# A change to a kernel

A Trainium2 kernel in Tile. Each change is traced through the code before it is run; then its result is given, and at the end why.

## The inputs

From the reference program:

~~~python
kernel_name = 'mk_flamingo_gated_d1_seqx_r4_b375f2'
~~~

The reference program's inputs, by name, type and shape:

~~~text
x: float32 [4, 512, 512]
ctx_1024: float32 [4, 512, 256]
g_xattn: float32 [1]
g_ffn: float32 [1]
L0_xattn_in_proj_w: float32 [512, 256]
L0_xattn_conv_w: float32 [512, 4]
L0_xattn_conv_b: float32 [512]
L0_xattn_x_proj_w: float32 [48, 512]
L0_xattn_dt_proj_w: float32 [512, 16]
L0_xattn_dt_proj_b: float32 [512]
L0_xattn_A_log: float32 [512, 16]
L0_xattn_D: float32 [512]
L0_ffn_W1: float32 [7, 512, 512]
L0_ffn_Wg: float32 [7, 512, 512]
L0_ffn_W2: float32 [7, 512, 512]
L0_ffn_Ws1: float32 [512, 512]
L0_ffn_Wsg: float32 [512, 512]
L0_ffn_Ws2: float32 [512, 512]
L0_ffn_gate_w: float32 [512, 7]
L0_ffn_gate_b: float32 [7]
L0_ffn_biases: float32 [7]
~~~

## The kernel

This version passes the check below. Parts that the changes do not touch are left out, as marked.

~~~python
from contextlib import ExitStack
import concourse.bass as bass
import concourse.tile as tile
from concourse import mybir
from concourse.bass import ts
from concourse.masks import make_identity
from concourse._compat import with_exitstack
F32 = mybir.dt.float32
AF = mybir.ActivationFunctionType
ALU = mybir.AluOpType
AX = mybir.AxisListType
PSUM = bass.MemoryType.PSUM
DRAM = bass.MemoryType.DRAM
P = 128
NS = 16
DR = 16
DCONV = 4
NE = 7
TOPK = 3
EPS = 1e-5
NG = 2
I32 = mybir.dt.int32
CW, CB, DTB, DD, AL = 0, 4, 5, 6, 7
NPAR = 7 + NS
NW = NE + 1
# ... lines 26 to 45 left out
):
    nc = tc.nc
    B, L, D = x.shape
    NC = D // P
    NK = ctxT.shape[1] // P
    NX = DR + 2 * NS
    CHUNKS = [(b, 0, NC) for b in range(B)]
    n_full = lambda nt: nt * TOPK + 1
    n_slot = lambda nt: (nt * P * TOPK + NE * (P - 1)) // P
    NSLOT = n_slot(NC)
    const = ctx.enter_context(tc.tile_pool(name="const", bufs=1))
    one = ctx.enter_context(tc.tile_pool(name="one", bufs=1))
    two = ctx.enter_context(tc.tile_pool(name="two", bufs=2))
    store = ctx.enter_context(tc.tile_pool(name="store", bufs=1, space=DRAM))
    wpool = ctx.enter_context(tc.tile_pool(name="weights", bufs=2))
    small = ctx.enter_context(tc.tile_pool(name="small", bufs=2))
    dram = ctx.enter_context(tc.tile_pool(name="dram", bufs=2, space=DRAM))
    ps_h = ctx.enter_context(tc.tile_pool(name="ps_h", bufs=1, space=PSUM))
    ps_o = ctx.enter_context(tc.tile_pool(name="ps_o", bufs=1, space=PSUM))
    ps_t = ctx.enter_context(tc.tile_pool(name="ps_t", bufs=2, space=PSUM))
    ps_s = ctx.enter_context(tc.tile_pool(name="ps_s", bufs=1, space=PSUM))
    ps_a = ctx.enter_context(tc.tile_pool(name="ps_a", bufs=2, space=PSUM))
    ctx.enter_context(tc.manual_schedule())
    in_w = const.tile([P, NK, D], F32, tag="in_w", name="in_w")
    nc.sync.dma_start(in_w, in_wT.rearrange("(k p) e -> p k e", p=P))
    homes = [const.tile([P, NC, L], F32, tag=f"home{k}", name=f"home{k}") for k in range(5)]
    def load_ctx(b):
        if b == 1:
            cT = homes[4][:, 0:NK, :]
        else:
            cT = one.tile([P, NK, L], F32, tag="cT", name=f"cT_{b}")
        nc.sync.dma_start(cT, ctxT[b].rearrange("(k p) l -> p k l", p=P))
        return cT
    def load_x(b):
        xx = two.tile([P, NC, D], F32, tag="xx", name=f"xx_{b}")
        nc.sync.dma_start(xx, x[b].rearrange("(c p) d -> p c d", p=P))
        return xx
    ctxs, xxs = {0: load_ctx(0)}, {}
    pr = const.tile([P, NC, NPAR], F32, tag="pr", name="pr")
    nc.sync.dma_start(pr, par)
    x_w = const.tile([P, NC, NX], F32, tag="x_w", name="x_w")
    nc.sync.dma_start(x_w, x_wT.rearrange("(c p) k -> p c k", p=P))
    dt_w = const.tile([DR, D], F32, tag="dt_w", name="dt_w")
    nc.sync.dma_start(dt_w, dt_wT)
    gs = const.tile([P, 2], F32, tag="gs", name="gs")
    nc.sync.dma_start(gs, g.to_broadcast([P, 2]))
    ctxs[1] = load_ctx(1)
    xxs[0] = load_x(0)
    gw = const.tile([P, NC, NE], F32, tag="gw", name="gw")
    nc.sync.dma_start(gw, gate_w.rearrange("(c p) e -> p c e", p=P))
    gb = const.tile([NE, 1], F32, tag="gb", name="gb")
    nc.sync.dma_start(gb, gate_bb[:, 0:NE].rearrange("o e -> e o"))
    bias = const.tile([P, NE], F32, tag="bias", name="bias")
    nc.sync.dma_start(bias, gate_bb[:, NE : 2 * NE].to_broadcast([P, NE]))
    between = const.tile([P, 1], F32, tag="between", name="between")
    mhalf = const.tile([P, NC], F32, tag="mhalf", name="mhalf")
    nc.gpsimd.memset(mhalf, -0.5)
    ident = const.tile([P, P], F32, tag="ident", name="ident")
    make_identity(nc, ident)
    tie = const.tile([P, NE, NE], F32, tag="tie", name="tie")
# ... lines 106 to 108 left out
    before = const.tile([P, P], F32, tag="before", name="before")
    nc.gpsimd.memset(before, 1.0)
    nc.gpsimd.affine_select(
        before, before, pattern=[[1, P]], compare_op=ALU.is_gt, fill=0.0, base=0, channel_multiplier=-1
    )
    every = const.tile([P, P], F32, tag="every", name="every")
    nc.gpsimd.memset(every, 1.0)
    full_at = const.tile([P, NC], F32, tag="full_at", name="full_at")
    nc.gpsimd.iota(full_at, pattern=[[P, NC]], base=0, channel_multiplier=0,
                   allow_small_or_imprecise_dtypes=True)
    slot_no = const.tile([P, NSLOT], F32, tag="slot_no", name="slot_no")
    nc.gpsimd.iota(slot_no, pattern=[[1, NSLOT]], base=0, channel_multiplier=0,
                   allow_small_or_imprecise_dtypes=True)
    choice = const.tile([P, TOPK], F32, tag="choice", name="choice")
    nc.gpsimd.iota(choice, pattern=[[1, TOPK]], base=0, channel_multiplier=0,
                   allow_small_or_imprecise_dtypes=True)
    xs = [store.tile([NSLOT * P, D + NW], F32, tag=f"xs{k}", name=f"xs{k}") for k in range(2)]
    acc = store.tile([P + B * L, D], F32, tag="acc", name="acc")
    empty = two.tile([P, D + NW], F32, tag="xt", bufs=4, name="empty")
# ... lines 128 to 130 left out
    expert_no = const.tile([P, NE], F32, tag="expert_no", name="expert_no")
    nc.gpsimd.iota(expert_no, pattern=[[1, NE]], base=0, channel_multiplier=0,
                   allow_small_or_imprecise_dtypes=True)
    def clear():
        nc.sync.dma_start(acc[0:P, :], empty[:, 0:D])
        for dst in xs:
            for i in range(0, NSLOT, 6):
                k = min(6, NSLOT - i)
                nc.sync.dma_start(
                    dst[i * P : (i + k) * P, :].rearrange("(i p) d -> p i d", p=P),
                    empty.unsqueeze(1).to_broadcast([P, k, D + NW]),
                )
                yield
    tg = const.tile([P, 2], F32, tag="tg", name="tg")
    nc.scalar.activation(tg, gs, AF.Tanh)
    a_neg = const.tile([P, NC, NS], F32, tag="a_neg", name="a_neg")
    nc.scalar.activation(a_neg, pr[:, :, AL : AL + NS], AF.Exp)
    nc.vector.tensor_scalar(a_neg, a_neg, -1.0, None, ALU.mult)
    ALL = ((ps_s, "s"), (ps_h, "p1"), (ps_t, "pt"), (ps_h, "p2"), (ps_t, "pt"), (ps_o, "po"))
    SOME = ((ps_s, "s"), (ps_t, "pt"), (ps_o, "po"), (ps_t, "pt"))
    banks = ALL
    n_spare = 0
    def spare(name):
        nonlocal n_spare
        n_spare += 1
        pool, tag = banks[n_spare % len(banks)]
        return pool.tile([P, L], F32, tag=tag, name=name)
    def stats(st, mv, xx, c):
        nc.vector.bn_stats(st[:, c, :], xx[:, c, :])
        nc.vector.bn_aggr(mv[:, c, :], st[:, c, :])
    def row_scale(mv, what):
        n = mv.shape[1]
        ve = small.tile([P, n], F32, tag="ve", name=f"ve_{what}")
        nc.vector.tensor_scalar(ve, mv[:, :, 1], EPS, None, ALU.add)
        rstd = small.tile([P, n], F32, tag=f"rstd{what[0]}", name=f"rstd_{what}")
        nc.gpsimd.tensor_tensor(rstd, ve, mhalf[:, 0:n], ALU.pow)
        return rstd
    class Layer:
        def __init__(self, b, u, delta, y):
            self.b, self.u, self.delta, self.y = b, u, delta, y
            self.pin, self.pdt, self.z, self.ln = {}, {}, {}, {}
            self.n_rest = self.n_soft = self.n_du = self.n_mul = 0
            self.bcs, self.hs = {}, {}
        def in_proj(self, c, bank=None):
            cT = ctxs[self.b]
            self.pin[c] = bank or spare(f"pin_{self.b}_{c}")
            for k in range(NK):
                nc.tensor.matmul(
                    self.pin[c], in_w[:, k, ts(c, P)], cT[:, k, :], start=(k == 0), stop=(k == NK - 1)
                )
        def conv(self, c):
            pin = self.pin.pop(c)
            xc = self.u[:, c, :]
            last = CW + DCONV - 1
            nc.scalar.activation(
                xc, pin, AF.Identity, bias=pr[:, c, CB : CB + 1], scale=pr[:, c, last : last + 1]
            )
            for k in range(1, DCONV):
                nc.vector.scalar_tensor_tensor(
                    xc[:, k:], pin[:, 0 : L - k], pr[:, c, last - k : last - k + 1], xc[:, k:],
                    ALU.mult, ALU.add,
                )
        def silu(self, c):
            nc.scalar.activation(self.u[:, c, :], self.u[:, c, :], AF.Silu)
        def x_proj(self):
            self.pxd = spare(f"pxd_{self.b}")
            for c in range(NC):
                nc.tensor.matmul(
                    self.pxd[:NX, :], x_w[:, c, :], self.u[:, c, :], start=(c == 0), stop=(c == NC - 1)
                )
        def rows_out(self):
            self.xd = one.tile([NX, L], F32, tag="xd", name=f"xd_{self.b}")
            nc.scalar.copy(self.xd, self.pxd[:NX, :])
            self.rows = dram.tile([2, NS, L], F32, tag="rows", name=f"rows_{self.b}")
            nc.scalar.dma_start(self.rows.rearrange("k n l -> (k n) l"), self.xd[DR:NX, :])
        def load_bc(self, g0):
            bc = two.tile([P, 2, NG, L], F32, tag="bc", name=f"bc_{self.b}_{g0}")
            nc.sync.dma_start(bc, self.rows[:, g0 : g0 + NG, :].partition_broadcast(P))
            self.bcs[g0] = bc
        def dt_proj(self, c):
            self.pdt[c] = spare(f"pdt_{self.b}_{c}")
            nc.tensor.matmul(self.pdt[c], dt_w[:, ts(c, P)], self.xd[0:DR, :], start=True, stop=True)
        def abs_relu(self, c, by_vector=False):
            dtb = pr[:, c, DTB : DTB + 1]
            self.z[c] = two.tile([P, L], F32, tag="z", bufs=NC, name=f"z_{self.b}_{c}")
            pdt = self.pdt.pop(c)
            nc.scalar.activation(self.delta[:, c, :], pdt, AF.Relu, bias=dtb)
            self.by_vector = by_vector
            if by_vector:
                nc.vector.scalar_tensor_tensor(
                    self.z[c], self.delta[:, c, :], 2.0, pdt, ALU.mult, ALU.subtract
                )
            else:
                nc.scalar.activation(self.z[c], pdt, AF.Abs, bias=dtb)
        def exp(self, c):
            bias = pr[:, c, DTB : DTB + 1] if self.by_vector else 0.0
            nc.scalar.activation(self.z[c], self.z[c], AF.Exp, scale=-1.0, bias=bias)
        def log(self, c, own):
            if own:
                self.ln[c] = two.tile([P, L], F32, tag="t", bufs=3, name=f"ln_{self.b}_{c}")
            else:
                self.ln[c] = self.y[:, c, :]
            nc.scalar.activation(self.ln[c], self.z[c], AF.Ln, bias=1.0)
        def rest_of_z(self, c):
            assert c == self.n_rest
            self.n_rest += 1
            z = self.z[c]
            w = two.tile([P, L], F32, tag="t", bufs=3, name=f"w_{self.b}_{c}")
            nc.vector.tensor_scalar(w, z, 1.0, None, ALU.add)
            nc.vector.scalar_tensor_tensor(z, w, 1.0, z, ALU.subtract, ALU.subtract)
        def soft(self, c):
            if self.n_rest == c:
                self.rest_of_z(c)
            assert c == self.n_soft
            self.n_soft += 1
            z, ln = self.z.pop(c), self.ln.pop(c)
            nc.vector.tensor_tensor(z, ln, z, ALU.subtract)
            nc.vector.tensor_tensor(self.delta[:, c, :], self.delta[:, c, :], z, ALU.add)
        def d_u(self, c):
            assert c == self.n_du
            self.n_du += 1
            nc.scalar.activation(self.y[:, c, :], self.u[:, c, :], AF.Copy, scale=pr[:, c, DD : DD + 1])
        def mul(self, c):
            assert c == self.n_mul
            self.n_mul += 1
            if self.n_du == c:
                self.d_u(c)
            nc.vector.tensor_tensor(self.u[:, c, :], self.u[:, c, :], self.delta[:, c, :], ALU.mult)
    layers = {0: Layer(0, homes[0], homes[1], homes[2]), 1: Layer(1, homes[3], homes[4], homes[1])}
    loop_done, shared_done = set(), set()
    later = []
    def flush():
        while later:
            later.pop(0)()
    def ahead(ly):
        for c in range(NC):
            ly.in_proj(c)
            yield 0.0
            ly.conv(c)
            later.append(lambda c=c: ly.silu(c))
            yield 2.3
        flush()
        yield 0.0
        yield from ahead_delta(ly)
        for c0 in range(0, NC, 2):
            for c in range(c0, c0 + 2):
                ly.log(c, own=True)
            yield 0.0
            for c in range(c0, c0 + 2):
                ly.soft(c)
                yield 2.5
    def ahead_delta(ly):
        ly.x_proj()
        yield 0.0
        ly.rows_out()
        yield 0.0
        for c in range(NC):
            if c > 0:
                ly.abs_relu(c - 1)
            ly.dt_proj(c)
            yield 0.0
        ly.abs_relu(NC - 1)
        for c in range(NC):
            ly.exp(c)
        yield 0.0
    def front():
# ... lines 297 to 314 left out
        l1.in_proj(2, ps_a.tile([P, L], F32, tag="da", name="pin_1_2"))
        l1.in_proj(3, ps_s.tile([P, L], F32, tag="s", name="pin_1_3"))
# ... lines 317 to 329 left out
    def norm_x(b, c=None):
        if b not in normed_x:
            st = small.tile([P, NC, 6], F32, tag="st", name=f"st_z_{b}")
            mv = small.tile([P, NC, 2], F32, tag="mvz", name=f"mv_z_{b}")
            normed_x[b] = [st, mv]
        st, mv = normed_x[b]
        for k in range(NC) if c is None else [c]:
            stats(st, mv, xxs[b], k)
        if c is None or c == NC - 1:
            normed_x[b] = mv, row_scale(mv, f"z_{b}")
    def silus_x(b):
        mv, rstd = normed_x.pop(b)
        nmr = small.tile([P, NC], F32, tag="nmr", name=f"nmr_{b}")
        nc.vector.scalar_tensor_tensor(nmr, mv[:, :, 0], -1.0, rstd, ALU.mult, ALU.mult)
        sz = one.tile([P, NC, D + NW], F32, tag="xn", name=f"sz_{b}")
        szs = [sz[:, k, 0:L] for k in range(NC)]
        def silu_x(k):
            nc.scalar.activation(
                szs[k], xxs[b][:, k, :], AF.Silu, bias=nmr[:, k : k + 1], scale=rstd[:, k : k + 1]
            )
# ... lines 350 to 352 left out
    def loop(b, sums):
        ly = layers[b]
        u, delta, y = ly.u, ly.delta, ly.y
        if b > 0 and b + 1 < B:
            layers[b + 1] = Layer(b + 1, layers[b - 1].u, layers[b - 1].y, layers[b].delta)
        nxt = layers.get(b + 1)
        todo = iter(())
        if b == 0:
            todo = ahead_delta(nxt)
        elif nxt is not None:
            todo = ahead(nxt)
        szs = None
        steps = [(g0, c) for g0 in range(0, NS, NG) for c in range(NC)]
        def gate(c):
            total = y[:, c, :] if sums is None else sums[c]
            nc.vector.tensor_tensor(y[:, c, :], total, szs[c], ALU.mult)
        def finish(n, h):
# ... lines 370 to 377 left out
            if sums is None:
                if b - 1 in shared_done:
                    cost += next(todo, 0.0)
                if nxt is not None and g0 + NG == NS and 0 < c <= nxt.n_du:
                    nxt.mul(c - 1)
                    cost += 0.7
# ... lines 384 to 396 left out
            return cost
        def ready(layer, n):
            g0, c = steps[n]
            cost = 0.0
            if g0 == 0 and layer.n_soft == c:
                layer.soft(c)
                cost += 1.4
            if g0 == 0 and layer.n_mul == c:
                layer.mul(c)
                cost += 0.7
            return cost
        def product(layer, n):
            g0, c = steps[n]
            h = two.tile([P, NG, L], F32, tag="h", name=f"h_{layer.b}_{g0}_{c}")
            nc.gpsimd.tensor_tensor(
                h, layer.bcs[g0][:, 0], layer.u[:, c, :].unsqueeze(1).to_broadcast([P, NG, L]), ALU.mult
            )
            layer.hs[n] = h
        def decay(n, j):
            g0, c = steps[n]
            da = ps_a.tile([P, L], F32, tag="da", name=f"da_{b}_{g0}_{c}_{j}")
            nc.scalar.activation(da, delta[:, c, :], AF.Exp, scale=a_neg[:, c, g0 + j : g0 + j + 1])
            return da
        last = len(steps) - 1
        h_before = None
        for n, (g0, c) in enumerate(steps):
# ... lines 423 to 425 left out
            if n not in ly.hs:
                cost += ready(ly, n)
                product(ly, n)
            das = []
            if b == 0:
                das = [decay(n, j) for j in range(NG)]
            if n < last:
                cost += ready(ly, n + 1)
            if sums is not None and g0 == 0:
                nc.tensor.matmul(sums[c], ident, y[:, c, :], start=True, stop=False)
            h = ly.hs.pop(n)
            for j in range(NG):
                da = das[j] if das else decay(n, j)
                nc.vector.tensor_tensor_scan(h[:, j, :], da, h[:, j, :], 0.0, ALU.mult, ALU.add)
            if n < last:
                product(ly, n + 1)
            elif nxt is not None and nxt.n_mul > 0:
                product(nxt, 0)
            if b == 0 and g0 == 0:
                if c == 0:
# ... lines 446 to 470 left out
        cost = finish(last, h_before)
        gate(NC - 1)
        if b == 0:
            cost += ready(nxt, 0)
            product(nxt, 0)
        loop_done.add(b)
        for d in todo:
            cost += d
        yield cost + (2.0 if sums is not None else 2.7)
    def ssm(sums):
        for b in range(B):
            yield from loop(b, sums if b == 0 else None)
    held, routed = {}, {}
    def post(q):
        b, t0, nt = CHUNKS[q]
        y, xx = layers[b].y, xxs[b]
        st = small.tile([P, nt, 6], F32, tag="st", name=f"st_f_{q}")
        mv = small.tile([P, nt, 2], F32, tag="mvf", name=f"mv_f_{q}")
        for t in range(nt):
            pt = spare(f"pt_{q}_{t}")
            for c in range(NC):
                nc.tensor.transpose(pt[:, ts(c, P)], y[:, c, ts(t0 + t, P)], ident)
            x_t = xx[:, t0 + t, :]
            nc.vector.scalar_tensor_tensor(x_t, pt, tg[:, 0:1], x_t, ALU.mult, ALU.add)
            nc.vector.bn_stats(st[:, t, :], x_t)
            nc.vector.bn_aggr(mv[:, t, :], st[:, t, :])
            yield 1.7, 1.7
        rstd = row_scale(mv, f"f_{q}")
        xnT = layers[b].u[:, :, 0 : nt * P]
        xns = one.tile([P, NC, D + NW], F32, tag="xn", name=f"xn_{q}")
        yield 1.5, 1.5, True
        for t in range(nt):
            xn = xns[:, t, 0:D]
            nc.vector.tensor_scalar(
                xn, xx[:, t0 + t, :], mv[:, t, 0:1], rstd[:, t : t + 1], ALU.subtract, ALU.mult
            )
            pn = spare(f"pn_{q}_{t}").rearrange("p (c q) -> p c q", c=NC)
            for c in range(NC):
                nc.tensor.transpose(pn[:, c, :], xn[:, ts(c, P)], ident)
            nc.scalar.copy(xnT[:, :, ts(t, P)], pn)
            yield 1.0, 1.0
        nc.gpsimd.iota(
            xns[:, 0:nt, D + NE], pattern=[[P, nt]], base=P + b * L + t0 * P, channel_multiplier=1,
            allow_small_or_imprecise_dtypes=True,
        )
        normed[q] = xnT, xns
    normed = {}
    def route(q):
        _, _, nt = CHUNKS[q]
        M, slots = nt * P, n_slot(nt)
        xnT, xns = normed.pop(q)
# ... lines 522 to 524 left out
        lg = two.tile([P, L], F32, tag="t", bufs=3, name=f"lg_{q}")
# ... lines 526 to 531 left out
        def tile_(name, shape):
            return small.tile([P, *shape], F32, tag=name, name=f"{name}_{q}")
        def over_t(ap):
            return ap.unsqueeze(1).to_broadcast([P, nt, NE])
        def over_e(ap):
            return ap.unsqueeze(2).to_broadcast([P, nt, NE])
# ... lines 538 to 540 left out
        nc.vector.tensor_tensor(pb, pg, over_e(s), ALU.subtract)
        nc.scalar.activation(pb, pb, AF.Exp)
        s2 = tile_("s2", [nt])
        nc.vector.tensor_reduce(s2, pb, AX.X, ALU.add)
        nc.vector.reciprocal(s2, s2)
        nc.vector.tensor_tensor(pb, pb, over_e(s2), ALU.mult)
# ... lines 547 to 552 left out
        be = bp.unsqueeze(3).to_broadcast(full)
# ... lines 554 to 592 left out
        tiles = tile_("tiles", [NE])
# ... lines 594 to 597 left out
        pos = tile_("pos", [nt, NE])
# ... lines 599 to 606 left out
        place = small.tile([P, nt, TOPK], I32, tag="place", name=f"place_{q}")
# ... lines 608 to 617 left out
        table = small.tile([P, slots + 1], I32, tag="table", name=f"table_{q}")
# ... lines 619 to 630 left out
    class Weights:
        def __init__(self, what, src):
            self.what, self.src, self.t = what, src, {}
        def load(self, k, into=None):
            t = into or wpool.tile([P, NC, D], F32, tag=f"w{k}", name=f"w{k}_{self.what}")
            nc.sync.dma_start(t, self.src(k))
            self.t[k] = t
    def shared_weights(q):
        return Weights(f"s{q}", lambda k: (ws1, wsg, ws2)[k].rearrange("(c p) h -> p c h", p=P))
    def tile_weights(q, i, table):
        e = nc.values_load(
            table[0:1, i : i + 1], engines=[mybir.EngineType.SP], min_val=0, max_val=NE - 1,
            skip_runtime_bounds_check_because="a count of comparisons, cut off at NE - 1",
        )
        return Weights(
            f"{q}_{i}", lambda k: (w1, wg, w2)[k][bass.ds(e, 1)].rearrange("o (c p) h -> p (o c) h", p=P)
        )
    def turn(src, what):
        pt = ps_t.tile([P, NC, P], F32, tag="pt", name=f"pt_{what}")
        for c in range(NC):
            nc.tensor.transpose(pt[:, c, :], src[:, ts(c, P)], ident)
        return pt
    def turned(pt, what):
        t = two.tile([P, NC, P], F32, tag="turned", bufs=3, name=f"turned_{what}")
        nc.scalar.copy(t, pt)
        return t
    def mm(pool, tag, name, lhs, rhs, n=D):
        p = pool.tile([P, D], F32, tag=tag, name=name)
        for c in range(NC):
            nc.tensor.matmul(p[:, 0:n], lhs(c), rhs(c), start=(c == 0), stop=(c == NC - 1))
        return p
    def rows_in(q, i):
        xt = two.tile([P, D + NW], F32, tag="xt", bufs=4, name=f"xt_{q}_{i}")[:, 0:D]
        nc.sync.dma_start(xt, xs[q % 2][ts(i, P), 0:D])
        return xt
    def slot_rows(q, expert):
        b, _, nt = CHUNKS[q]
        slots = n_slot(nt)
        ex = small.tile([P, slots, NW], F32, tag="ex", name=f"ex_{q}")
        nc.sync.dma_start(ex, xs[q % 2][0 : slots * P, D : D + NW].rearrange("(i p) c -> p i c", p=P))
        yield
        of = small.tile([P, slots, NE], F32, tag="of", name=f"of_{q}")
        nc.vector.tensor_tensor(
            of,
            expert.unsqueeze(2).to_broadcast([P, slots, NE]),
            expert_no.unsqueeze(1).to_broadcast([P, slots, NE]),
            ALU.is_equal,
        )
        nc.vector.tensor_tensor(of, of, ex[:, :, 0:NE], ALU.mult)
        weight = small.tile([P, slots], F32, tag="weight", name=f"weight_{q}")
        nc.vector.tensor_reduce(weight, of, AX.X, ALU.add)
        nc.vector.scalar_tensor_tensor(weight, ex[:, :, NE], P + b * L - 0.5, weight, ALU.is_gt, ALU.mult)
        row = small.tile([P, slots], I32, tag="row", name=f"row_{q}")
        nc.vector.tensor_copy(row, ex[:, :, NE])
        yield weight, row
    def out_scaled(q, i, po):
        yo = two.tile([P, D], F32, tag="yo", bufs=3, name=f"yo_{q}_{i}")
        nc.scalar.activation(yo, po, AF.Copy, scale=slot_of[q][0][:, i : i + 1])
        return yo
    def add_rows(q, i, yo):
        nc.gpsimd.indirect_dma_start(
            acc, bass.IndirectOffsetOnAxis(ap=slot_of[q][1][:, i : i + 1], axis=0), yo, None,
            compute_op=ALU.add,
        )
    def rows_done(b):
        for t in range(NC):
            nc.sync.dma_start(out[b, ts(t, P), :], acc[P + b * L + t * P : P + b * L + (t + 1) * P, :])
    slot_of = {}
    def rest(q, i, table, n, into):
        with tc.If(n > i):
            what = f"{q}_{i}"
            w = tile_weights(q, i, table)
            for k in range(3):
                w.load(k, into[k])
            xT = turned(turn(rows_in(q, i), f"x_{what}"), f"x_{what}")
            p1 = mm(ps_h, "p1", f"p1_{what}", lambda c: xT[:, c, :], lambda c: w.t[0][:, c, :])
            p2 = mm(ps_h, "p2", f"p2_{what}", lambda c: xT[:, c, :], lambda c: w.t[1][:, c, :])
            h = two.tile([P, D], F32, tag="sg", name=f"h_{what}")
            nc.scalar.activation(h, p1, AF.Silu)
            nc.vector.tensor_tensor(h, h, p2, ALU.mult)
            hT = turned(turn(h, f"h_{what}"), f"h_{what}")
            po = mm(ps_o, "po", f"po_{what}", lambda c: hT[:, c, :], lambda c: w.t[2][:, c, :])
            add_rows(q, i, out_scaled(q, i, po))
            if i + 1 < n_slot(CHUNKS[q][2]):
                rest(q, i + 1, table, n, into)
    SLOT = 3.5
    def experts(q):
        nonlocal banks
        b, t0, nt = CHUNKS[q]
        M, last_tile = nt * P, n_full(nt) - 1
        slots = n_slot(nt)
        part = SLOT * nt / NC
        xx = xxs[b]
        xnT, _ = normed[q]
        ws = held.pop(q)
        W = {-1: ws}
        hTs = layers[b].y[:, :, 0:M]
        xt, xT, hs, hT = {}, {}, {}, {}
        way = route(q)
        def sgs(hc, p1):
            sg = two.tile([P, L], F32, tag="sg", name=f"sgs_{q}_{hc}")
            nc.scalar.activation(sg[:, 0:M], p1[:, 0:M], AF.Silu)
            return sg
        def half(k, hc):
            pool, tag = (((ps_h, "p1"), (ps_o, "po")), ((ps_h, "p2"), (ps_t, "pt")))[k][hc % 2]
            return mm(
                pool, tag, f"p{k + 1}s_{q}_{hc}", lambda c: ws.t[k][:, c, ts(hc, P)], lambda c: xnT[:, c, :], M
            )
        def hidden(hc):
            p2, sg = p2s.pop(hc), sg_s.pop(hc)
            nc.vector.tensor_tensor(hTs[:, hc, :], sg[:, 0:M], p2[:, 0:M], ALU.mult)
        p2s, sg_s = {}, {}
        next(way)
        banks = SOME[:1]
        yield part, 0.0
        for hc in range(NC):
            if hc == 0:
                next(way)
            elif hc > 1:
                next(way, None)
            p1 = half(0, hc)
            if hc == 1:
                next(way)
# ... lines 754 to 757 left out
            yield part, (4.1 if hc == 1 else 0), hc in (1, 2)
            if hc > 0:
                hidden(hc - 1)
            sg_s[hc] = sgs(hc, p1)
            p2s[hc] = half(1, hc)
            next(way, None)
            yield part, (5.5 if hc == 0 else 0.7), hc == 1
        for _ in way:
            pass
        W[1] = tile_weights(q, 1, table)
        W[1].load(0)
        def add_shared(t):
            x_t = xx[:, t0 + t, :]
            nc.vector.scalar_tensor_tensor(x_t, pos.pop(t), tg[:, 1:2], x_t, ALU.mult, ALU.add)
            first = P + b * L + (t0 + t) * P
            nc.sync.dma_start(acc[first : first + P, :], x_t)
        def second(t, cs):
            if t not in pos:
                pool, tag = ((ps_h, "p1"), (ps_o, "po"), (ps_h, "p2"), (ps_t, "pt"))[t]
                pos[t] = pool.tile([P, D], F32, tag=tag, name=f"pos_{q}_{t}")
            for c in cs:
                nc.tensor.matmul(
                    pos[t], hTs[:, c, ts(t, P)], ws.t[2][:, c, :], start=(c == 0), stop=(c == NC - 1)
                )
        pos = {}
        second(0, range(NC - 1))
        second(1, range(1))
        hidden(NC - 1)
        W[1].load(1)
        yield SLOT, 0.7
        second(1, range(1, NC - 1))
        second(0, [NC - 1])
        second(1, [NC - 1])
        for i in range(4):
            xt[i] = rows_in(q, i)
        yield SLOT, 0.0
        for t in range(2, nt):
            second(t, range(NC))
            add_shared(t - 2)
            yield SLOT, 0.75
        W[1].load(2)
        pt = turn(xt.pop(0), f"x_{q}_0")
        for t in range(nt - 2, nt):
            add_shared(t)
        shared_done.add(b)
        pth, po, yos = {}, {}, {}
        rows_of_slots = slot_rows(q, expert)
        xT[0] = turned(pt, f"x_{q}_0")
        for i in range(last_tile + 2):
            real = i <= last_tile
            if real:
                what = f"{q}_{i}"
                p1 = mm(ps_h, "p1", f"p1_{what}", lambda c: xT[i][:, c, :], lambda c: W[i].t[0][:, c, :])
            if i - 2 in po:
                yos[i - 2] = out_scaled(q, i - 2, po.pop(i - 2))
            if i == 0:
                next(rows_of_slots)
                if b > 0:
                    rows_done(b - 1)
            if real and i + 1 <= last_tile and i >= 1:
                W[i + 1].load(1)
            if i == last_tile:
# ... lines 820 to 823 left out
            if real:
                yield SLOT, 0.0
            if i - 2 in yos:
                add_rows(q, i - 2, yos.pop(i - 2))
            if i == 1:
                slot_of[q] = next(rows_of_slots)
                if b + 2 < B:
                    xxs[b + 2] = load_x(b + 2)
            if real:
                h = two.tile([P, D], F32, tag="sg", name=f"h_{what}")
                nc.scalar.activation(h, p1, AF.Silu)
                flush()
                hs[i] = h
                if 2 <= i + 1 <= last_tile:
                    W[i + 1].load(2)
                if 4 <= i + 3 <= last_tile:
                    xt[i + 3] = rows_in(q, i + 3)
            if i - 1 in hs:
                pth[i - 1] = turn(hs.pop(i - 1), f"h_{q}_{i - 1}")
            if real:
                p2 = mm(ps_h, "p2", f"p2_{what}", lambda c: xT[i][:, c, :], lambda c: W[i].t[1][:, c, :])
                yield SLOT + 0.6, 0.0
            if i - 1 in pth:
                hT[i - 1] = turned(pth.pop(i - 1), f"h_{q}_{i - 1}")
            if real:
                nc.vector.tensor_tensor(hs[i], hs[i], p2, ALU.mult)
                if i + 2 <= last_tile:
                    W[i + 2] = tile_weights(q, i + 2, table)
                    W[i + 2].load(0)
            if i + 1 <= last_tile:
                pt = turn(xt.pop(i + 1), f"x_{q}_{i + 1}")
                xT[i + 1] = turned(pt, f"x_{q}_{i + 1}")
            if i - 1 in hT:
                po[i - 1] = mm(
                    ps_o, "po", f"po_{q}_{i - 1}", lambda c: hT[i - 1][:, c, :], lambda c: W[i - 1].t[2][:, c, :]
                )
            yield SLOT + 0.6, 0.7
            if i == last_tile:
                into = [
                    wpool.tile([P, NC, D], F32, tag=f"w{k}", name=f"w{k}_r{q}") for k in range(3)
                ]
            if i == last_tile and q + 1 < len(CHUNKS):
                held[q + 1] = shared_weights(q + 1)
                for k in range(2):
                    held[q + 1].load(k)
        i = last_tile
        add_rows(q, i, out_scaled(q, i, po.pop(i)))
# ... lines 871 to 875 left out
    def moe():
        nonlocal banks
        for q, (b, _, _) in enumerate(CHUNKS):
            while b not in loop_done:
                yield None
            banks = ALL
            yield from post(q)
            banks = SOME
            yield from experts(q)
    def first_loads():
        for k in range(3):
            held[0].load(k)
            yield
        yield from clear()
        xxs[1] = load_x(1)
        yield
    held[-1] = wpool.tile([P, 2, NG, L], F32, tag="w0", name="hc")
    front()
    held[0] = shared_weights(0)
    early = first_loads()
    sums = [
        pool.tile([P, L], F32, tag=tag, name=f"sum_{c}")
        for c, (pool, tag) in enumerate(((ps_h, "p1"), (ps_h, "p2"), (ps_o, "po"), (ps_t, "pt")))
    ]
    banks = SOME[:1]
    steps = ssm(sums)
    tV = tP = 0.0
    for slot in moe():
# ... lines 904 to 909 left out
        must = len(slot) > 2 and slot[2]
# ... lines 911 to 916 left out
def kernel(**inputs):
# ... lines 918 to 946 left out
    for name, v in ins:
        v = _np.ascontiguousarray(v)
        arrays[f"in_{name}_dram"] = v
        args.append(
            nc.dram_tensor(f"in_{name}_dram", v.shape, _mybir.dt.from_np(v.dtype), kind="ExternalInput").ap()
        )
    args.append(nc.dram_tensor("out_0_dram", a["x"].shape, _mybir.dt.float32, kind="ExternalOutput").ap())
# ... lines 954 to 958 left out
~~~

## The check

Each version is built for the chip and then run in the instruction-level simulator with its race detector on. The run must end, and the outputs must be finite and agree with the reference within bounds. A version can fail by a data race, a semaphore race, a deadlock, NaN or inf, wrong values, a read of memory that it has not written, or a refusal by the build. The simulator fills memory that was never written with NaN and refuses most reads of bytes that still belong to an earlier tile. Tile gives a tile its slot at its first write; tiles of one tag take their slots in the order in which the code first writes them, while other ready work may be reordered; a deadlock over slots is found when the kernel is built. The race detector takes semaphore waits and drains, with what follows from them, as order. Queue order serves between TensorE's matmuls and transposes, except in the row-tile case below; on another engine it does not order a compute instruction's write after an earlier compute instruction's read, whatever the distance. It also counts as data races, when nothing orders them, two engines on one PSUM bank and 32-partition quadrant, reads included; two matmuls from different row tiles of one tiling mode into one bank and quadrant; and two Pool instructions in which different Q7 cores both read or both write the same 16 partitions, the cores being counted from each operand's start partition. A wait on an engine's compute instruction covers its earlier compute instructions. Most reads of SBUF or PSUM bytes last written under another tensor's name are refused, padding included.

## Change 1, to the kernel above

~~~diff
--- before.py
+++ after.py
@@ -170,7 +170,7 @@
             self.b, self.u, self.delta, self.y = b, u, delta, y
             self.pin, self.pdt, self.z, self.ln = {}, {}, {}, {}
             self.n_rest = self.n_soft = self.n_du = self.n_mul = 0
-            self.bcs, self.hs = {}, {}
+            self.bcs, self.hs, self.das = {}, {}, {}
         def in_proj(self, c, bank=None):
             cT = ctxs[self.b]
             self.pin[c] = bank or spare(f"pin_{self.b}_{c}")
@@ -352,7 +352,7 @@
         return szs
     def loop(b, sums):
         ly = layers[b]
-        u, delta, y = ly.u, ly.delta, ly.y
+        y = ly.y
         if b > 0 and b + 1 < B:
             layers[b + 1] = Layer(b + 1, layers[b - 1].u, layers[b - 1].y, layers[b].delta)
         nxt = layers.get(b + 1)
@@ -361,6 +361,7 @@
             todo = ahead_delta(nxt)
         elif nxt is not None:
             todo = ahead(nxt)
+        n_todo, done = 2 * NC + 1 + (NC + 3) + 3 * (NC // 2), [0]
         szs = None
         steps = [(g0, c) for g0 in range(0, NS, NG) for c in range(NC)]
         def gate(c):
@@ -377,7 +378,10 @@
             nc.vector.tensor_tensor(hc, h, bc[:, 1], ALU.mult)
             if sums is None:
                 if b - 1 in shared_done:
-                    cost += next(todo, 0.0)
+                    left = max(n_todo - done[0], 0)
+                    for _ in range(max(1, -(-left // max(1, len(steps) - NC - n)))):
+                        done[0] += 1
+                        cost += next(todo, 0.0)
                 if nxt is not None and g0 + NG == NS and 0 < c <= nxt.n_du:
                     nxt.mul(c - 1)
                     cost += 0.7
@@ -412,11 +416,13 @@
                 h, layer.bcs[g0][:, 0], layer.u[:, c, :].unsqueeze(1).to_broadcast([P, NG, L]), ALU.mult
             )
             layer.hs[n] = h
-        def decay(n, j):
+        def decay(layer, n):
             g0, c = steps[n]
-            da = ps_a.tile([P, L], F32, tag="da", name=f"da_{b}_{g0}_{c}_{j}")
-            nc.scalar.activation(da, delta[:, c, :], AF.Exp, scale=a_neg[:, c, g0 + j : g0 + j + 1])
-            return da
+            layer.das[n] = []
+            for k in range(g0, g0 + NG):
+                da = ps_a.tile([P, L], F32, tag="da", name=f"da_{layer.b}_{k}_{c}")
+                nc.scalar.activation(da, layer.delta[:, c, :], AF.Exp, scale=a_neg[:, c, k : k + 1])
+                layer.das[n].append(da)
         last = len(steps) - 1
         h_before = None
         for n, (g0, c) in enumerate(steps):
@@ -426,21 +432,21 @@
             if n not in ly.hs:
                 cost += ready(ly, n)
                 product(ly, n)
-            das = []
-            if b == 0:
-                das = [decay(n, j) for j in range(NG)]
+            if n not in ly.das:
+                decay(ly, n)
             if n < last:
                 cost += ready(ly, n + 1)
             if sums is not None and g0 == 0:
                 nc.tensor.matmul(sums[c], ident, y[:, c, :], start=True, stop=False)
             h = ly.hs.pop(n)
-            for j in range(NG):
-                da = das[j] if das else decay(n, j)
+            for j, da in enumerate(ly.das.pop(n)):
                 nc.vector.tensor_tensor_scan(h[:, j, :], da, h[:, j, :], 0.0, ALU.mult, ALU.add)
             if n < last:
                 product(ly, n + 1)
+                decay(ly, n + 1)
             elif nxt is not None and nxt.n_mul > 0:
                 product(nxt, 0)
+                decay(nxt, 0)
             if b == 0 and g0 == 0:
                 if c == 0:
                     nxt.conv(NC - 1)
@@ -473,6 +479,7 @@
         if b == 0:
             cost += ready(nxt, 0)
             product(nxt, 0)
+            decay(nxt, 0)
         loop_done.add(b)
         for d in todo:
             cost += d
@@ -486,33 +493,57 @@
         y, xx = layers[b].y, xxs[b]
         st = small.tile([P, nt, 6], F32, tag="st", name=f"st_f_{q}")
         mv = small.tile([P, nt, 2], F32, tag="mvf", name=f"mv_f_{q}")
-        for t in range(nt):
-            pt = spare(f"pt_{q}_{t}")
+        pts, pns = {}, {}
+        xnT = layers[b].u[:, :, 0 : nt * P]
+        def turn_y(t):
+            pts[t] = spare(f"pt_{q}_{t}")
             for c in range(NC):
-                nc.tensor.transpose(pt[:, ts(c, P)], y[:, c, ts(t0 + t, P)], ident)
+                nc.tensor.transpose(pts[t][:, ts(c, P)], y[:, c, ts(t0 + t, P)], ident)
+        def add_y(t):
             x_t = xx[:, t0 + t, :]
-            nc.vector.scalar_tensor_tensor(x_t, pt, tg[:, 0:1], x_t, ALU.mult, ALU.add)
+            nc.vector.scalar_tensor_tensor(x_t, pts.pop(t), tg[:, 0:1], x_t, ALU.mult, ALU.add)
             nc.vector.bn_stats(st[:, t, :], x_t)
             nc.vector.bn_aggr(mv[:, t, :], st[:, t, :])
-            yield 1.7, 1.7
+        def norm(t):
+            nc.vector.tensor_scalar(
+                xns[:, t, 0:D], xx[:, t0 + t, :], mv[:, t, 0:1], rstd[:, t : t + 1],
+                ALU.subtract, ALU.mult,
+            )
+        def turn_xn(t):
+            pns[t] = spare(f"pn_{q}_{t}").rearrange("p (c q) -> p c q", c=NC)
+            for c in range(NC):
+                nc.tensor.transpose(pns[t][:, c, :], xns[:, t, ts(c, P)], ident)
+        def copy_xn(t):
+            nc.scalar.copy(xnT[:, :, ts(t, P)], pns.pop(t))
+        pairs = [range(t, min(t + 2, nt)) for t in range(0, nt, 2)]
+        def each(f, ts_):
+            for t in ts_:
+                f(t)
+        each(turn_y, pairs[0])
+        yield 1.6, 0.0
+        for k, pair in enumerate(pairs):
+            each(add_y, pair)
+            if k + 1 < len(pairs):
+                each(turn_y, pairs[k + 1])
+                yield 1.6, 3.2
         rstd = row_scale(mv, f"f_{q}")
-        xnT = layers[b].u[:, :, 0 : nt * P]
         xns = one.tile([P, NC, D + NW], F32, tag="xn", name=f"xn_{q}")
-        yield 1.5, 1.5, True
-        for t in range(nt):
-            xn = xns[:, t, 0:D]
-            nc.vector.tensor_scalar(
-                xn, xx[:, t0 + t, :], mv[:, t, 0:1], rstd[:, t : t + 1], ALU.subtract, ALU.mult
-            )
-            pn = spare(f"pn_{q}_{t}").rearrange("p (c q) -> p c q", c=NC)
-            for c in range(NC):
-                nc.tensor.transpose(pn[:, c, :], xn[:, ts(c, P)], ident)
-            nc.scalar.copy(xnT[:, :, ts(t, P)], pn)
-            yield 1.0, 1.0
         nc.gpsimd.iota(
             xns[:, 0:nt, D + NE], pattern=[[P, nt]], base=P + b * L + t0 * P, channel_multiplier=1,
             allow_small_or_imprecise_dtypes=True,
         )
+        yield 0.0, 3.4, True
+        each(norm, pairs[0])
+        yield 0.0, 1.4
+        for k, pair in enumerate(pairs):
+            if k > 0:
+                each(copy_xn, pairs[k - 1])
+            else:
+                for more in pairs[1:]:
+                    each(norm, more)
+            each(turn_xn, pair)
+            yield 1.8, (1.4 if k == 0 else 0.0)
+        each(copy_xn, pairs[-1])
         normed[q] = xnT, xns
     normed = {}
     def route(q):
@@ -540,6 +571,7 @@
         pb = tile_("pb", [nt, NE])
         nc.vector.tensor_tensor(pb, pg, over_e(s), ALU.subtract)
         nc.scalar.activation(pb, pb, AF.Exp)
+        yield
         s2 = tile_("s2", [nt])
         nc.vector.tensor_reduce(s2, pb, AX.X, ALU.add)
         nc.vector.reciprocal(s2, s2)
@@ -645,8 +677,8 @@
         return Weights(
             f"{q}_{i}", lambda k: (w1, wg, w2)[k][bass.ds(e, 1)].rearrange("o (c p) h -> p (o c) h", p=P)
         )
-    def turn(src, what):
-        pt = ps_t.tile([P, NC, P], F32, tag="pt", name=f"pt_{what}")
+    def turn(src, what, bank=(ps_t, "pt")):
+        pt = bank[0].tile([P, NC, P], F32, tag=bank[1], name=f"pt_{what}")
         for c in range(NC):
             nc.tensor.transpose(pt[:, c, :], src[:, ts(c, P)], ident)
         return pt
@@ -702,18 +734,18 @@
             w = tile_weights(q, i, table)
             for k in range(3):
                 w.load(k, into[k])
-            xT = turned(turn(rows_in(q, i), f"x_{what}"), f"x_{what}")
+            xT = turned(turn(rows_in(q, i), f"x_{what}", (ps_h, "p2")), f"x_{what}")
             p1 = mm(ps_h, "p1", f"p1_{what}", lambda c: xT[:, c, :], lambda c: w.t[0][:, c, :])
             p2 = mm(ps_h, "p2", f"p2_{what}", lambda c: xT[:, c, :], lambda c: w.t[1][:, c, :])
             h = two.tile([P, D], F32, tag="sg", name=f"h_{what}")
             nc.scalar.activation(h, p1, AF.Silu)
             nc.vector.tensor_tensor(h, h, p2, ALU.mult)
-            hT = turned(turn(h, f"h_{what}"), f"h_{what}")
+            hT = turned(turn(h, f"h_{what}", (ps_h, "p1")), f"h_{what}")
             po = mm(ps_o, "po", f"po_{what}", lambda c: hT[:, c, :], lambda c: w.t[2][:, c, :])
             add_rows(q, i, out_scaled(q, i, po))
             if i + 1 < n_slot(CHUNKS[q][2]):
                 rest(q, i + 1, table, n, into)
-    SLOT = 3.5
+    SLOT = 3.75
     def experts(q):
         nonlocal banks
         b, t0, nt = CHUNKS[q]
@@ -723,54 +755,44 @@
         xx = xxs[b]
         xnT, _ = normed[q]
         ws = held.pop(q)
-        W = {-1: ws}
+        W = {}
         hTs = layers[b].y[:, :, 0:M]
         xt, xT, hs, hT = {}, {}, {}, {}
         way = route(q)
-        def sgs(hc, p1):
-            sg = two.tile([P, L], F32, tag="sg", name=f"sgs_{q}_{hc}")
-            nc.scalar.activation(sg[:, 0:M], p1[:, 0:M], AF.Silu)
-            return sg
+        p1s, p2s, sg_s, pos = {}, {}, {}, {}
         def half(k, hc):
             pool, tag = (((ps_h, "p1"), (ps_o, "po")), ((ps_h, "p2"), (ps_t, "pt")))[k][hc % 2]
-            return mm(
+            (p1s, p2s)[k][hc] = mm(
                 pool, tag, f"p{k + 1}s_{q}_{hc}", lambda c: ws.t[k][:, c, ts(hc, P)], lambda c: xnT[:, c, :], M
             )
+        def sgs(hc):
+            sg_s[hc] = two.tile([P, L], F32, tag="sg", name=f"sgs_{q}_{hc}")
+            nc.scalar.activation(sg_s[hc][:, 0:M], p1s.pop(hc)[:, 0:M], AF.Silu)
         def hidden(hc):
-            p2, sg = p2s.pop(hc), sg_s.pop(hc)
-            nc.vector.tensor_tensor(hTs[:, hc, :], sg[:, 0:M], p2[:, 0:M], ALU.mult)
-        p2s, sg_s = {}, {}
+            nc.vector.tensor_tensor(hTs[:, hc, :], sg_s.pop(hc)[:, 0:M], p2s.pop(hc)[:, 0:M], ALU.mult)
         next(way)
         banks = SOME[:1]
         yield part, 0.0
         for hc in range(NC):
-            if hc == 0:
-                next(way)
-            elif hc > 1:
-                next(way, None)
-            p1 = half(0, hc)
+            if hc > 0:
+                sgs(hc - 1)
+            next(way, None)
+            half(0, hc)
+            yield part, (2.8 if hc == 1 else 0.0), hc == 1
+            if hc > 0:
+                hidden(hc - 1)
+            next(way, None)
             if hc == 1:
-                next(way)
                 expert, table = routed.pop(q)
                 W[0] = tile_weights(q, 0, table)
                 for k in range(3):
                     W[0].load(k)
-            yield part, (4.1 if hc == 1 else 0), hc in (1, 2)
-            if hc > 0:
-                hidden(hc - 1)
-            sg_s[hc] = sgs(hc, p1)
-            p2s[hc] = half(1, hc)
-            next(way, None)
-            yield part, (5.5 if hc == 0 else 0.7), hc == 1
+            half(1, hc)
+            yield part, (0.4, 4.8, 0.7, 0.7)[hc], hc < 3
         for _ in way:
             pass
         W[1] = tile_weights(q, 1, table)
         W[1].load(0)
-        def add_shared(t):
-            x_t = xx[:, t0 + t, :]
-            nc.vector.scalar_tensor_tensor(x_t, pos.pop(t), tg[:, 1:2], x_t, ALU.mult, ALU.add)
-            first = P + b * L + (t0 + t) * P
-            nc.sync.dma_start(acc[first : first + P, :], x_t)
         def second(t, cs):
             if t not in pos:
                 pool, tag = ((ps_h, "p1"), (ps_o, "po"), (ps_h, "p2"), (ps_t, "pt"))[t]
@@ -779,95 +801,118 @@
                 nc.tensor.matmul(
                     pos[t], hTs[:, c, ts(t, P)], ws.t[2][:, c, :], start=(c == 0), stop=(c == NC - 1)
                 )
-        pos = {}
+        def add_shared(t):
+            x_t = xx[:, t0 + t, :]
+            nc.vector.scalar_tensor_tensor(x_t, pos.pop(t), tg[:, 1:2], x_t, ALU.mult, ALU.add)
+            first = P + b * L + (t0 + t) * P
+            nc.sync.dma_start(acc[first : first + P, :], x_t)
+        sgs(NC - 1)
         second(0, range(NC - 1))
         second(1, range(1))
+        yield SLOT, 0.0
         hidden(NC - 1)
         W[1].load(1)
+        second(1, range(1, NC - 1))
+        second(2, range(2))
         yield SLOT, 0.7
-        second(1, range(1, NC - 1))
-        second(0, [NC - 1])
-        second(1, [NC - 1])
         for i in range(4):
             xt[i] = rows_in(q, i)
+        second(2, range(2, NC - 1))
+        for t in range(3):
+            second(t, [NC - 1])
         yield SLOT, 0.0
-        for t in range(2, nt):
-            second(t, range(NC))
-            add_shared(t - 2)
-            yield SLOT, 0.75
+        add_shared(0)
+        second(3, range(NC))
+        pt = turn(xt.pop(0), f"x_{q}_0")
+        yield SLOT, 0.75
+        add_shared(1)
+        add_shared(2)
         W[1].load(2)
-        pt = turn(xt.pop(0), f"x_{q}_0")
-        for t in range(nt - 2, nt):
-            add_shared(t)
-        shared_done.add(b)
-        pth, po, yos = {}, {}, {}
+        xT[0] = turned(pt, f"x_{q}_0")
+        p1, p2, ptx, pth, po, yos = {}, {}, {}, {}, {}, {}
         rows_of_slots = slot_rows(q, expert)
-        xT[0] = turned(pt, f"x_{q}_0")
-        for i in range(last_tile + 2):
-            real = i <= last_tile
-            if real:
-                what = f"{q}_{i}"
-                p1 = mm(ps_h, "p1", f"p1_{what}", lambda c: xT[i][:, c, :], lambda c: W[i].t[0][:, c, :])
-            if i - 2 in po:
-                yos[i - 2] = out_scaled(q, i - 2, po.pop(i - 2))
+        def gated(i):
+            nc.vector.tensor_tensor(hs[i], hs[i], p2.pop(i), ALU.mult)
+        def turn_h(i):
+            pth[i] = turn(hs.pop(i), f"h_{q}_{i}")
+        def copy_h(i):
+            hT[i] = turned(pth.pop(i), f"h_{q}_{i}")
+        def output(i):
+            po[i] = mm(ps_o, "po", f"po_{q}_{i}", lambda c: hT[i][:, c, :], lambda c: W[i].t[2][:, c, :])
+        def out(i):
+            yos[i] = out_scaled(q, i, po.pop(i))
+        for i in range(last_tile + 1):
+            what = f"{q}_{i}"
+            if i > 0:
+                gated(i - 1)
+            if i > 1:
+                copy_h(i - 2)
+            p1[i] = mm(ps_h, "p1", f"p1_{what}", lambda c: xT[i][:, c, :], lambda c: W[i].t[0][:, c, :])
             if i == 0:
+                add_shared(3)
+                shared_done.add(b)
                 next(rows_of_slots)
                 if b > 0:
                     rows_done(b - 1)
-            if real and i + 1 <= last_tile and i >= 1:
+            if i == 1:
+                slot_of[q] = next(rows_of_slots)
+                if b + 2 < B:
+                    xxs[b + 2] = load_x(b + 2)
+            if i > 0 and i + 1 <= last_tile:
                 W[i + 1].load(1)
+            if i > 2:
+                W[i - 1].load(2)
             if i == last_tile:
                 n = nc.values_load(
                     table[0:1, slots : slots + 1], min_val=0, max_val=slots,
                     skip_runtime_bounds_check_because="no more tiles than slots can be in use",
                 )
-            if real:
-                yield SLOT, 0.0
-            if i - 2 in yos:
-                add_rows(q, i - 2, yos.pop(i - 2))
-            if i == 1:
-                slot_of[q] = next(rows_of_slots)
-                if b + 2 < B:
-                    xxs[b + 2] = load_x(b + 2)
-            if real:
-                h = two.tile([P, D], F32, tag="sg", name=f"h_{what}")
-                nc.scalar.activation(h, p1, AF.Silu)
-                flush()
-                hs[i] = h
-                if 2 <= i + 1 <= last_tile:
-                    W[i + 1].load(2)
-                if 4 <= i + 3 <= last_tile:
-                    xt[i + 3] = rows_in(q, i + 3)
-            if i - 1 in hs:
-                pth[i - 1] = turn(hs.pop(i - 1), f"h_{q}_{i - 1}")
-            if real:
-                p2 = mm(ps_h, "p2", f"p2_{what}", lambda c: xT[i][:, c, :], lambda c: W[i].t[1][:, c, :])
-                yield SLOT + 0.6, 0.0
-            if i - 1 in pth:
-                hT[i - 1] = turned(pth.pop(i - 1), f"h_{q}_{i - 1}")
-            if real:
-                nc.vector.tensor_tensor(hs[i], hs[i], p2, ALU.mult)
-                if i + 2 <= last_tile:
-                    W[i + 2] = tile_weights(q, i + 2, table)
-                    W[i + 2].load(0)
-            if i + 1 <= last_tile:
-                pt = turn(xt.pop(i + 1), f"x_{q}_{i + 1}")
-                xT[i + 1] = turned(pt, f"x_{q}_{i + 1}")
-            if i - 1 in hT:
-                po[i - 1] = mm(
-                    ps_o, "po", f"po_{q}_{i - 1}", lambda c: hT[i - 1][:, c, :], lambda c: W[i - 1].t[2][:, c, :]
-                )
-            yield SLOT + 0.6, 0.7
+            yield SLOT, 0.7
+            if i > 2:
+                out(i - 3)
+            if i < last_tile:
+                ptx[i + 1] = turn(xt.pop(i + 1), f"x_{q}_{i + 1}")
+            p2[i] = mm(ps_h, "p2", f"p2_{what}", lambda c: xT[i][:, c, :], lambda c: W[i].t[1][:, c, :])
+            if 4 <= i + 3 <= last_tile:
+                xt[i + 3] = rows_in(q, i + 3)
+            yield SLOT + 0.6, 0.0
+            if i < last_tile:
+                xT[i + 1] = turned(ptx.pop(i + 1), f"x_{q}_{i + 1}")
+            hs[i] = two.tile([P, D], F32, tag="sg", name=f"h_{what}")
+            nc.scalar.activation(hs[i], p1.pop(i), AF.Silu)
+            flush()
+            if i > 0:
+                turn_h(i - 1)
+            if i + 2 <= last_tile:
+                W[i + 2] = tile_weights(q, i + 2, table)
+                W[i + 2].load(0)
+            if i > 1:
+                output(i - 2)
+            if i > 2:
+                add_rows(q, i - 3, yos.pop(i - 3))
             if i == last_tile:
-                into = [
-                    wpool.tile([P, NC, D], F32, tag=f"w{k}", name=f"w{k}_r{q}") for k in range(3)
-                ]
-            if i == last_tile and q + 1 < len(CHUNKS):
-                held[q + 1] = shared_weights(q + 1)
-                for k in range(2):
-                    held[q + 1].load(k)
+                W[i].load(2)
+                into = [wpool.tile([P, NC, D], F32, tag=f"w{k}", name=f"w{k}_r{q}") for k in range(3)]
+                if q + 1 < len(CHUNKS):
+                    held[q + 1] = shared_weights(q + 1)
+                    for k in range(2):
+                        held[q + 1].load(k)
+            yield SLOT + 0.6, 0.0
         i = last_tile
-        add_rows(q, i, out_scaled(q, i, po.pop(i)))
+        gated(i)
+        out(i - 2)
+        copy_h(i - 1)
+        output(i - 1)
+        turn_h(i)
+        yield SLOT + 0.6, 0.7
+        add_rows(q, i - 2, yos.pop(i - 2))
+        copy_h(i)
+        out(i - 1)
+        output(i)
+        yield SLOT, 0.0
+        add_rows(q, i - 1, yos.pop(i - 1))
+        out(i)
+        add_rows(q, i, yos.pop(i))
         if q + 1 < len(CHUNKS):
             held[q + 1].load(2)
         rest(q, last_tile + 1, table, n, into)
@@ -875,13 +920,21 @@
             rows_done(b)
     def moe():
         nonlocal banks
+        posts = [post(q) for q in range(len(CHUNKS))]
         for q, (b, _, _) in enumerate(CHUNKS):
             while b not in loop_done:
                 yield None
             banks = ALL
-            yield from post(q)
+            yield from posts[q]
             banks = SOME
-            yield from experts(q)
+            for slot in experts(q):
+                yield slot
+                if q + 1 < len(CHUNKS) and CHUNKS[q + 1][0] in loop_done:
+                    others, banks = banks, SOME[:2]
+                    piece = next(posts[q + 1], None)
+                    banks = others
+                    if piece is not None:
+                        yield piece
     def first_loads():
         for k in range(3):
             held[0].load(k)
~~~

### Trace

1. The hunks in order.
 - `Layer` gains `das`. `loop` drops `u, delta`.
 - `n_todo, done` are added and `todo` is pulled several times per `finish`.
 - `decay(layer, n)` makes both `da` tiles (ps_a, bufs 2). It is called one step ahead, and for `nxt` at a loop's end.
 - `post` works in pairs. The iota is the first write of `xns`, before the norms.
 - `route` gains one yield.
 - `turn` takes a bank. `rest` turns into p2 and p1 instead of pt.
 - `SLOT` becomes 3.75. The shared expert is reordered over p1/po/p2/pt, and the routed tiles form a deeper pipeline over `turned`, `sg`, `yo`, `xt`, w0..w2.
 - `moe` advances `posts[q + 1]` between slots of `experts(q)`, with `banks` set to `SOME[:2]` = s, pt.

2. Decay ahead: do two `da` slots suffice? At n=0 `decay(ly, 0)` fills both. The two scans read both, then `product(ly, 1)` and `decay(ly, 1)` reuse them. A middle step is the same. At n=31 `decay(nxt, 0)` comes after the scans of 31, and the next loop's `if n not in ly.das` skips a second one. `pin_1_2` also sits in `da`, but the passing code already wrote both decays of step 0 at this place, so its slot had to be free there. Slots are sufficient on the printed lines.

3. Is `delta` final when read? `ready(ly, n + 1)` runs before `decay(ly, n + 1)` and does `soft(c)` in the first group. For `nxt`, `nxt.n_mul > 0` means that `mul(0)` ran, and `ahead` did its softs first. In loop 0, `ready(nxt, 0)` precedes. `nxt.y` is `layers[b].delta`, which `d_u` overwrites; decays now stand earlier than before, so no read moves behind such a write. Settled by those `ready` calls.

4. Pull count. `ahead` yields 8 + 1 + (2+4+1) + 6 = 22; `n_todo` = 9 + 7 + 6 = 22. At n=0, ceil(22/28)=1. If the gate opens at n=20, ceil(22/8)=3 pulls follow. Inside `ahead`, every spare tile is read before the next is made (`in_proj`/`conv`, `x_proj`/`rows_out`, `abs_relu(c-1)`/`dt_proj(c)`), so one s bank serves at any pull rate. Tag `t`: two `ln` plus one `w` is 3 of 3, and `soft` frees them.

5. `post` pairs. `turn_y(0), turn_y(1)`, then `add_y` on both, then `turn_y(2), turn_y(3)`: two spare banks open. Two consecutive `spare` calls under `SOME[:2]` give s and pt, one each. Under ALL, two successive entries never need the same single-buffer tag. `copy_xn` of the previous pair precedes `turn_xn`. `rstd` and `xns` are bound before `norm` runs. The iota writes only column D+NE, while norm writes 0:D of the same tile. The last `copy_xn` precedes `normed[q] = xnT, xns`. Every byte that `turn_xn` reads comes from `norm`: pair 0 before, pairs[1:] at k=0.

6. Route count. Formerly the nexts before `routed.pop(q)` were 1+1+1+1=4. Now they are 1, two at hc=0, two at hc=1, so 5, with one extra yield after the Exp. If that yield lies within the first four segments, the same point is reached. The pop itself needs `routed[q]` from left-out lines, so their exact place is not visible.

7. Shared expert. `half(0,2)` takes p1 after `sgs(0)`; `half(1,2)` takes p2 after `hidden(0)`. `sgs(3)` frees po before `second(1, range(1))`. `second(0, range(3))` reads hTs 0..2, with `hidden(2)` done at hc=3. Column 3 is read only after `hidden(3)`. Each pos group has its own bank, with start at c=0 and stop at c=3, so interleaved groups do not clear each other's bits; the Trainium skill's PSUM page makes that clearing local to a bank and quadrant. `second(3)` takes pt and the x0 turn the other pt; `turned(pt)` and `add_shared(3)` free them before the turn of x1.

8. Routed pipeline, `last_tile` = 12, slots = 2425//128 = 18.
 - p1[i] is read by the Silu in step i. p2[i] is read by `gated(i)` at the head of i+1, before p2[i+1].
 - `hs[i]` (sg, bufs 2): hs[i-2] was turned in step i-1, so it fits.
 - po: `out(i-3)` in the second part of step i precedes `output(i-2)`. The tail runs out(10), output(11), out(11), output(12), out(12).
 - `turned`, 3 slots: at most hT[i-2], xT[i], xT[i+1].
 - xt: xt[4] at i=1 replaces the turned xt[0].

9. Weights. W[1].load(2) replaces ws.t[2] after `second(3)`. At i=3 W[2].load(2) replaces W[0].t[2], read by output(0) at i=2, and output(2) comes at i=4. At i=12 W[11].load(2) is followed by output(10), then W[12].load(2) takes W[10]'s slot. `held[q+1].load(2)` takes W[11]'s slot after output(11), and `into[2]` takes W[12]'s after output(12). w0 and w1: W[i+1].load(1) replaces W[i-1].t[1] after p2[i-1]; W[i+2].load(0) follows p1[i]. No load waits on something behind it in the code.

10. `slot_of[q]` is set at i=1 and first used at i=3. `rows_in` for 0..3 comes after `for _ in way`. `load_x(b+2)` takes the xx slot of b after `add_shared(3)`.

11. Can early `post(q+1)` jam pt? In the steady loop the expert holds one pt at a time (ptx, or pth until `copy_h`), and post holds at most one, so 2 of 2. In the tail, `copy_h(11)` precedes `turn_h(12)`. `rest` no longer uses pt, so a post tile left open across the If does no harm. In `rest`, p2 is read by `turned` before the p2 matmul, and p1 by the Silu before the h turn.

12. What if `post(q+1)` starts during the shared phase? After the x0 turn, pos[3] and pt_x0 hold both pt slots; a third would wait for a later release, and xn (bufs 1) would want to be rewritten before route(q) finished. That needs loop b+1 finished that early. `sz_{b+1}` shares the single xn slot with xn_q and must be gated before `loop_done.add`, so xn_q is likely read by then. The pacing is in left-out lines of the driver, so this place remains open but improbable.

13. Early post against homes: `xnT` is layers[b+1].u, whose loop is finished. Layer b+3, which reuses it, is filled by a `todo` whose pulls in `finish` are gated on `shared_done`. The s bank is likely free as well, because the pulls of `ahead` in `finish` of loop b+2 wait for `shared_done` of b+1. An exhausted `posts[q]` yields nothing, and `normed[q]` stands.

14. Left-out parts of `finish` and `loop` could name `u` or `delta`; nothing printed does.

15. Weighing: slots, weights and values close on printed lines. The riskiest new access is post(q+1)'s pt tile beside the expert's, closed by `copy_h(i - 2)` ahead of each new turn, subject to the pacing in step 12. The forecast is a pass, with a slot deadlock as the main alternative.

Verdict before the run: it passes the check (chance of passing: 75 in 100).

### Result

The version passed the check. It also gave the right result on a Trainium2 chip.

## Why change 1 passed

A near version deadlocked:

~~~text
DeadlockException: Deadlock detected!
Tile pt_x_0_13_2243 (needed by I-2234, BassTileConditionalBlock from kernel.py::732) is waiting for a slot of tag 'pt' of pool 'ps_t' (bufs=2); only 1 of that tag's slots is held (by pt_1_2_2214), but this control-flow block can't start until as many are free as its body uses.
If the tiles on a line above must be live at the same time, raise bufs= for their tag or give some of them another tag.
  line 1007, in kernel: with _tile.TileContext(nc) as tc:
~~~

From that version to this one:

~~~diff
--- before.py
+++ after.py
@@ -678,6 +678,6 @@
             f"{q}_{i}", lambda k: (w1, wg, w2)[k][bass.ds(e, 1)].rearrange("o (c p) h -> p (o c) h", p=P)
         )
-    def turn(src, what):
-        pt = ps_t.tile([P, NC, P], F32, tag="pt", name=f"pt_{what}")
+    def turn(src, what, bank=(ps_t, "pt")):
+        pt = bank[0].tile([P, NC, P], F32, tag=bank[1], name=f"pt_{what}")
         for c in range(NC):
             nc.tensor.transpose(pt[:, c, :], src[:, ts(c, P)], ident)
@@ -735,5 +735,5 @@
             for k in range(3):
                 w.load(k, into[k])
-            xT = turned(turn(rows_in(q, i), f"x_{what}"), f"x_{what}")
+            xT = turned(turn(rows_in(q, i), f"x_{what}", (ps_h, "p2")), f"x_{what}")
             p1 = mm(ps_h, "p1", f"p1_{what}", lambda c: xT[:, c, :], lambda c: w.t[0][:, c, :])
             p2 = mm(ps_h, "p2", f"p2_{what}", lambda c: xT[:, c, :], lambda c: w.t[1][:, c, :])
@@ -741,5 +741,5 @@
             nc.scalar.activation(h, p1, AF.Silu)
             nc.vector.tensor_tensor(h, h, p2, ALU.mult)
-            hT = turned(turn(h, f"h_{what}"), f"h_{what}")
+            hT = turned(turn(h, f"h_{what}", (ps_h, "p1")), f"h_{what}")
             po = mm(ps_o, "po", f"po_{what}", lambda c: hT[:, c, :], lambda c: w.t[2][:, c, :])
             add_rows(q, i, out_scaled(q, i, po))
~~~

The place most likely to break is the tag `pt` (bufs=2), now that `moe` calls `next(posts[q + 1], None)` between slots of `experts(q)`. With `banks` set to `SOME[:2]`, each pair of `spare` calls takes one `s` and one `pt`. The pair `turn_y(2)`, `turn_y(3)` is left open at a yield, and its `add_y` comes in a later piece.

If `experts(q)` ends with such a tile open, `rest` opens `with tc.If(n > i)` before the release. The near version's body turned x and h into `pt`. The message says that the block of `pt_x_0_13` cannot start until as many slots are free as its body uses, with one held by `pt_1_2`. That rule comes from the message. The release, `add_y(2)`, stands behind the block, hence the cycle.

Here the body calls `turn(rows_in(q, i), f"x_{what}", (ps_h, "p2"))` and `turn(h, f"h_{what}", (ps_h, "p1"))`, so of the PSUM tags it uses only p1, p2 and po. `SOME[:2]` never gives those to `post`, and `gated(i)`, the last Silu and `out(i)` read them before `rest`. Inside the body, `turned` reads p2 before the p2 product is made, and the Silu reads p1 before h is turned.

The trace in hindsight. The forecast was right. Step 11 decided it: "`rest` no longer uses pt, so a post tile left open across the If does no harm", which is what the near version's message confirms. 22 yields, 2425//128 = 18, `last_tile` = 12 and 4 against 5 calls of `next` recount correctly. Step 15 named the post's pt tile beside the expert's, closed by `copy_h(i - 2)`, as the riskiest access, where the block in `rest` was the tighter place. Step 12's doubt is settled by the pass; the message fits it, since in the near version `post(1)` had only reached `turn_y(2)` when `experts(0)` ended. Steps 2, 6, 12 and 14 leaned on left-out lines, step 2 also on the passing code for the slot of `pin_1_2`.

To carry over. When a change interleaves another generator's work before a `tc.If`, list the tiles it can leave open there and compare them with every tag that the block's body uses: in the near version the block could not start until as many `pt` slots were free as its body used, although the release of the tile left open stands after it.
